# A change to a kernel

A Trainium2 kernel in Tile. Each change is traced through the code before it is run; then its result is given, and at the end why.

## The inputs

From the reference program:

~~~python
kernel_name = 'mk_gnn_preln_d1_gnn_r8_8262ed'
_drawn_inputs = setup_inputs
def setup_inputs(seed: int=0):
    np.random.seed(seed)
    _w = jnp.asarray
    def _rec_inputs():
        import jax
        import jax.numpy as jnp
        _gk = jax.random.key(seed)
        x = -0.0002117 + 1 * jax.random.normal(jax.random.fold_in(_gk, 1), (6250, 512), jnp.float32)
        src = jax.random.randint(jax.random.fold_in(_gk, 2), (100000,), 0, 6250, jnp.int32)
        dst = jax.random.randint(jax.random.fold_in(_gk, 3), (100000,), 0, 6250, jnp.int32)
        _o = jnp.argsort(dst, stable=True)
        src = src[_o]
        dst = dst[_o]
        return (x, src, dst)
    x, src, dst = _rec_inputs()
    def _L0_gnn_setup():
        import jax, jax.numpy as jnp
        import numpy as np
        N = 6250
        E = 20000
        D = 512
        H = 512
        NEG_SLOPE = 0.01
        def _cheb_norm(src, dst, n):
            deg = jax.ops.segment_sum(jnp.ones((src.shape[0],), jnp.float32), src, num_segments=n)
            dinv = jnp.where(deg > 0, jax.lax.rsqrt(jnp.maximum(deg, 1.0)), 0.0)
            return -dinv[src] * dinv[dst]
        def _cheb_conv(x, src, dst, norm, W0, W1, b):
            def prop(h):
                return jax.ops.segment_sum(h[src] * norm[:, None], dst, num_segments=x.shape[0])
            out = x @ W0
            tx1 = prop(x)
            out = out + tx1 @ W1
            return out + b
        def _layer_norm(x, gamma, beta, eps=1e-05):
            mu = jnp.mean(x, axis=-1, keepdims=True)
            var = jnp.mean(jnp.square(x - mu), axis=-1, keepdims=True)
            return (x - mu) * jax.lax.rsqrt(var + eps) * gamma + beta
        key = jax.random.key(seed)
        ks = jax.random.split(key, 8)
        s_in = 1.0 / np.sqrt(D)
        s_h = 1.0 / np.sqrt(H)
        x = jax.random.normal(ks[0], (N, D), jnp.float32)
        edge_index = jax.random.randint(ks[1], (2, E), 0, N, dtype=jnp.int64)
        return {'x': x, 'W1_0': jax.random.normal(ks[2], (D, H), jnp.float32) * s_in, 'W1_1': jax.random.normal(ks[3], (D, H), jnp.float32) * s_in, 'b1': jnp.zeros((H,), jnp.float32), 'gamma': jnp.ones((H,), jnp.float32), 'beta': jnp.zeros((H,), jnp.float32), 'W2_0': jax.random.normal(ks[4], (H, H), jnp.float32) * s_h, 'W2_1': jax.random.normal(ks[5], (H, H), jnp.float32) * s_h, 'b2': jnp.zeros((H,), jnp.float32), 'edge_index': edge_index}
    _L0_gnn_all = _L0_gnn_setup()
    _L0_gnn_in = {k: v for k, v in _L0_gnn_all.items() if k in ('W1_0', 'W1_1', 'b1', 'gamma', 'beta', 'W2_0', 'W2_1', 'b2')}
    del _L0_gnn_all
    return {'x': x, 'src': src, 'dst': dst, 'L0_gnn_W1_0': _L0_gnn_in['W1_0'], 'L0_gnn_W1_1': _L0_gnn_in['W1_1'], 'L0_gnn_b1': _L0_gnn_in['b1'], 'L0_gnn_gamma': _L0_gnn_in['gamma'], 'L0_gnn_beta': _L0_gnn_in['beta'], 'L0_gnn_W2_0': _L0_gnn_in['W2_0'], 'L0_gnn_W2_1': _L0_gnn_in['W2_1'], 'L0_gnn_b2': _L0_gnn_in['b2']}
def setup_inputs(seed=0):
    import zlib
    import numpy as np
    out = dict(_drawn_inputs(seed))
    spreads = {'L0_gnn_b1': (0.0, 0.1),
     'L0_gnn_gamma': (1.0, 0.2),
     'L0_gnn_beta': (0.0, 0.1),
     'L0_gnn_b2': (0.0, 0.1)}
    factors = {}
    for name, (base, spread) in spreads.items():
        noise = np.random.default_rng([zlib.crc32(name.encode()), seed]).standard_normal(out[name].shape)
        drawn = base * np.exp(spread * noise) if base else spread * noise
        out[name] = jnp.asarray(drawn.astype(out[name].dtype))
    for name, factor in factors.items():
        out[name] = (out[name] * factor).astype(out[name].dtype)
    return out
~~~

## The kernel

This version passes the check below. Parts that the changes do not touch are left out, as marked.

~~~python
import math
from contextlib import ExitStack
from itertools import zip_longest
import concourse.bass as bass
import concourse.tile as tile
from concourse import mybir
from concourse._compat import with_exitstack
F32 = mybir.dt.float32
BF = mybir.dt.bfloat16
I32 = mybir.dt.int32
U8 = mybir.dt.uint8
AF = mybir.ActivationFunctionType
OP = mybir.AluOpType
# ... lines 14 to 18 left out
P = 128
# ... lines 20 to 23 left out
Q = 32
NQ = P // Q
STEP = 3
DRIFT = 32
RE = 14
RAW = 76
PAD = 16
LATE = 3
AHEAD_OF = 27
JOIN = 12
FIRST = 4
# ... lines 35 to 40 stand in the diff
    slots, prev, last = list(range(lent)), [-1] * lent, {}
    size = most
    while len(slots) < 2 * chunks:
        for k in range(size):
# ... lines 45 to 54 stand in the diff
    KD = D // P
    for lo in range(0, P, Q):
        of = bass.AP(tensor=w.tensor, offset=w.offset + (lo // Q) * P * D, ap=[[D, Q], [Q * D, KD], [1, D]])
        nc.sync.dma_start(t[lo : lo + Q], of)
@with_exitstack
def gnn_kernel(
    ctx: ExitStack,
# ... lines 62 to 74 left out
):
    nc = tc.nc
    N, D = x.shape
    E = src.shape[0]
    NB = -(-N // P)
# ... lines 80 to 82 left out
    KD = D // P
    NC = -(-E // P)
    NG = -(-NC // P)
    TAIL = E % P
    NU = -(-NC // STEP)
    NS = -(-NU // NQ)
    unit = [max(0, NU - NQ * (NS - g)) for g in range(NS + 1)]
    rows = [min(P, N - i * P) for i in range(NB)]
    LAST = 18
    W = D + PAD
    const = ctx.enter_context(tc.tile_pool(name="const", bufs=1))
    dram = ctx.enter_context(tc.tile_pool(name="dram", bufs=1, space=bass.MemoryType.DRAM))
    def dup(ap, n):
        return bass.AP(tensor=ap.tensor, offset=ap.offset, ap=[[0, n], [1, ap.shape[0]]])
    tab = [dram.tile([n, w], F32, name=f"tab{i}") for i, (n, w) in enumerate(((NB * P, W), (N + 1, D)))]
    zero_row = (NB - LATE) * P
    assert N < NB * P
    ident = const.tile([P, P], F32, name="ident")
    iota_r = const.tile([P, P], F32, name="iota_r")
    ones = const.tile([P, 1], F32, name="ones")
    eps = const.tile([P, 1], F32, name="eps")
    root_eps = const.tile([P, 1], F32, name="root_eps")
    dinv = const.tile([P, NB], F32, name="dinv")
    ndinv = const.tile([P, NB], F32, name="ndinv")
    sdinv = const.tile([P, NB], F32, name="sdinv")
    root = const.tile([P, NB], F32, name="root")
    ln = const.tile([P, 2, NB], F32, name="ln")
    dlx = const.tile([P, 1 + STEP * NQ * NS + 1], F32, name="dlx")
    first = const.tile([P, NQ * NS + 1], F32, name="first")
    node_of = const.tile([P, NS], F32, name="node_of")
    minus = const.tile([P, 1], F32, name="minus")
# ... lines 114 to 118 left out
    sidx = const.tile([P, NC], I32, name="sidx")
    w_sb = [const.tile([P, KD, D], F32, name=f"w{i}") for i in range(2)]
# ... lines 121 to 124 left out
    quads = const.tile([P, 4 * P], BF, name="quads")
    src_hi = const.tile([P, RAW], F32, name="src_hi")
    p_id = const.tile([P, 1], F32, name="p_id")
    stay = ExitStack()
    places = stay.enter_context(tc.tile_pool(name="places", bufs=1)).tile([P, RE + NB, W], F32, name="places")
    w_at = NB - 2 * KD
    R = RE + w_at
# ... lines 132 to 140 stand in the diff
    src_i = ep.tile([EP, EJ], I32, name="src_i")
    diff = ep.tile([P, P], F32, name="diff")
    FG = NC // P - (E % (P * P) == 0)
    chunks = [ep.tile([P, NG, P], I32, name=name) for name in ("src_c", "dst_c")]
    def load_chunks(t, ids, lo, hi):
        nc.sync.dma_start(t[:, lo:hi, :], ids[lo * P * P : hi * P * P].rearrange("(g c e) -> c g e", c=P, e=P))
# ... lines 147 to 165 left out
    def load_x(i0, n):
        t = places[:, RE + i0 : RE + i0 + n, :D]
        full = sum(r == P for r in rows[i0 : i0 + n])
        if full:
            nc.sync.dma_start(t[:, :full, :],
                              x[i0 * P : (i0 + full) * P, :].rearrange("(i p) d -> p i d", p=P))
        for lo, hi in parts(rows[i0 + n - 1]) if full < n else ():
            at = (i0 + full) * P
            nc.sync.dma_start(t[lo:hi, full, :], x[at + lo : at + hi, :])
# ... lines 175 to 209 left out
    nc.gpsimd.iota(iota_r, pattern=[[1, P]], base=0, channel_multiplier=0,
                   allow_small_or_imprecise_dtypes=True)
# ... lines 212 to 223 left out
    with tc.tile_pool(name="turn_ps", bufs=1, space=bass.MemoryType.PSUM) as wps:
        with tc.issue_after(made.ins), tc.issue_after(rooted.ins):
            copied, turned = turn_src(wps, f, 0, 1)
    raw, issued, begun = FIRST, 0, []
    def gather_raw(after=None):
        nonlocal issued
        while issued < min(raw, X + RE + NB):
# ... lines 231 to 238 left out
            if after is not None:
                tc.add_manual_dep(got.ins, after.ins.name,
# ... lines 241 to 245 left out
    def open_to(t, after=None):
# ... lines 247 to 279 left out
    def turn_rest(wps):
        turn_src(wps, chunks[0].bitcast(F32)[:, 1:], 1, NG)
    def turn_dst(wps):
        with tc.issue_after(copied.ins):
            low = ep.tile([P, P], I32, name="low")
            nc.vector.tensor_single_scalar(low, chunks[0][:, 0, :], P - 1, op=OP.bitwise_and)
            nc.vector.tensor_copy(src_lo, low)
            nc.vector.tensor_copy(pick[:, :QUADS], ident[:, :QUADS])
            nc.vector.memset(dlx[:, 0:1], 0.0)
            nc.vector.memset(dlx[:, 1 + NC :], float(N))
        turned = chunks[1].bitcast(F32)
        nc.vector.tensor_scalar_add(turned, chunks[1], 1.0)
        dl_ps = wps.tile([P, NG * P], F32, name="dl_ps")
        for g in range(NG):
# ... lines 294 to 300 stand in the diff
        for q in range(NQ):
            for g, n in ((0, 1), (1, NS - 1)):
                at = STEP * (unit[g] + q)
                nc.tensor.matmul(row_ps[q * Q : (q + 1) * Q, g : g + n], last.to_broadcast([P, Q]),
                                 dlx[:, at : at + STEP * NQ * (n - 1) + 1 : STEP * NQ], start=True, stop=True)
        p_i = ep.tile([P, 1], I32, name="p_i")
        p_j = ep.tile([P, 1], F32, name="p_j")
        nc.vector.tensor_copy(p_i, p_id)
        nc.vector.tensor_single_scalar(p_i, p_i, Q - 1, op=OP.bitwise_and)
        nc.vector.tensor_copy(p_j, p_i)
        nc.vector.tensor_scalar(node_of, row_ps, p_j, None, op0=OP.add)
        nc.vector.tensor_scalar_mul(minus, last, -1.0)
        high = ep.tile([P, RAW], I32, name="high")
        nc.vector.tensor_single_scalar(high, sidx[:, :RAW], 7, op=OP.arith_shift_right)
        nc.vector.tensor_copy(src_hi, high)
    some = [*groups[:6], (groups[6][0], NB - LAST - groups[6][0])]
# ... lines 317 to 322 left out
    both = ep.tile([P, NB, 2, 2], F32, name="both")
    with tc.tile_pool(name="deg", bufs=1) as dp, tc.tile_pool(name="onehot", bufs=2) as ohp, tc.tile_pool(
        name="deg_ps", bufs=1, space=bass.MemoryType.PSUM
    ) as dps:
# ... lines 327 to 339 left out
        for g in range(EJ // (2 * GJ)):
# ... lines 341 to 362 left out
            if g in (1, 2):
                with tc.tile_pool(name="turn_ps", bufs=3 - g, space=bass.MemoryType.PSUM) as wps:
# ... lines 365 to 371 left out
    with tc.tile_pool(name="fold", bufs=1) as dp, tc.tile_pool(
        name="fold_ps", bufs=1, space=bass.MemoryType.PSUM
    ) as dps:
# ... lines 375 to 380 left out
        some = dp.tile([P, NB], F32, name="some")
        nc.vector.tensor_scalar_max(root, deg, 1.0)
        nc.scalar.activation(root, root, AF.Sqrt)
        nc.vector.tensor_single_scalar(some, deg, 0.0, op=OP.is_gt)
# ... lines 385 to 387 left out
    for i0, n in others:
# ... lines 389 to 397 left out
        nc.vector.tensor_copy(places[:, RE + i0 : RE + i0 + n, D : D + 1], dinv[:, cols, None])
        make_table(i0, n)
    early = NB - LAST
    nc.sync.dma_start(tab[0][: early * P, D : D + 1].rearrange("(i p) o -> p i o", p=P), dinv[:, :early, None])
    nc.vector.tensor_mul(sc[:, 0, :], rs_all, dinv)
    nc.vector.tensor_mul(sc[:, 1, :], nb_all, dinv)
    edges.close()
    unseen = const.tile([1, 1], I32, name="unseen")
    n_unseen = usual_path(tc, locals())
    stay.close()
    with tc.If(n_unseen > 0):
        general_path(tc, x, src, dst, bias1, bias2, gam, bet, w_sb, (W1_1, W1_0), (W2_1, W2_0), dinv, ndinv, ident, iota_r,
# ... lines 410 to 423 stand in the diff
    UN = STEP * P * N / E
    mean = [UN * u for u in unit[:NS]] + [N]
    drift = [0] + [DRIFT] * (NS - 2) + [min(DRIFT, int(mean[NS - 1]) - (NB - 1) * P - 1), 0]
    assert drift[NS - 1] >= Q // 2
    inside = []
    for i, r in enumerate(rows):
        some = [g for g in range(NS) if mean[g] - drift[g] <= i * P + r and mean[g + 1] + drift[g + 1] > i * P]
        inside.append(range(some[0], some[-1] + 1))
    with ExitStack() as es:
        pool = es.enter_context(tc.tile_pool(name="main", bufs=2))
        psum = es.enter_context(tc.tile_pool(name="main_ps", bufs=2, space=bass.MemoryType.PSUM))
        es.enter_context(tc.manual_schedule(engines={PE, POOL, SP}))
        is_lo, found, looked, gathered, ahead = [], 0, 0, X + places.shape[1], 0
        behind, behind_rows, summed, members = {}, {}, {}, []
        own_h, own_x, agg, placed, started, pre, late, theres = {}, {}, {}, {}, {}, {}, {}, {}
        SHIFTED = D - D % P
        lidx = pool.tile([P, NC - SHIFTED], I32, name="lidx", bufs=1)
        eidx = pool.tile([P, AHEAD_OF], I32, name="eidx", bufs=1)
# ... lines 442 to 454 stand in the diff
            k = layer * NC + t
            return lent[k] if k < X else places[:, slot(k), :D]
        def gather_to(layer, summed_to):
            nonlocal gathered
            t = gathered
            while t < NC and prev[layer * NC + t] < layer * NC + summed_to:
                own_scale = layer == 0 and t >= RAW
                nc.gpsimd.indirect_dma_start(
                    out=places[:, slot(t), :] if own_scale else zr(layer, t), out_offset=None,
                    in_=x if layer == 0 and t < RAW else tab[layer],
                    in_offset=bass.IndirectOffsetOnAxis(
                        ap=lidx[:, t - SHIFTED : t - SHIFTED + 1] if layer and t >= SHIFTED else sidx[:, t : t + 1], axis=0))
# ... lines 467 to 486 left out
        def find(tag):
# ... lines 488 to 494 left out
            is_lo.append(pool.tile([P, D], F32, name="xt").rearrange("p (j e) -> p j e", j=4))
            nc.vector.tensor_scalar(is_lo[-1], ps, p_id, None, op0=OP.is_equal)
            found += 4
        def look_up(tag):
# ... lines 499 to 501 left out
            at_lo = psum.tile([P, 4, P], F32, name=tag)
            at = looked
            assert at + 4 <= gathered
            where = is_lo.pop(0)
            for j in range(4):
                nc.tensor.matmul(at_lo[:, j, : 2 * NB], where[:, j, :], sc.rearrange("p k b -> p (k b)"),
                                 start=True, stop=True)
            is_hi = pool.tile([P, D], F32, name="t")[:, : 4 * NB].rearrange("p (j b) -> p j b", j=4)
            nc.vector.tensor_tensor(is_hi, src_hi[:, at : at + 4, None].to_broadcast([P, 4, NB]),
                                    iota_r[:, None, :NB].to_broadcast([P, 4, NB]), op=OP.is_equal)
            both = pool.tile([P, D], F32, name="h", bufs=HELD)[:, : 8 * NB].rearrange("p (j k b) -> p j k b", j=4, k=2)
            nc.vector.tensor_tensor(both, at_lo[:, :, : 2 * NB].rearrange("p j (k b) -> p j k b", k=2),
                                    is_hi[:, :, None, :].to_broadcast([P, 4, 2, NB]), op=OP.mult)
            ac = pool.tile([P, 4, 2], F32, name="ac", bufs=4)
            nc.vector.tensor_reduce(ac, both, AX.X, OP.add)
            for j in range(4):
                nc.scalar.activation(zr(0, at + j), zr(0, at + j), AF.Relu, bias=ac[:, j, 1:2], scale=ac[:, j, 0:1])
            looked += 4
        def load_h(layer, i, to):
            own_h[i] = to
            of, r = tab[layer], rows[i]
            pitch = of.shape[1]
            start = of.offset + (i * P + (layer == 1 and i >= NB - LATE)) * pitch
            if r < P:
                nc.vector.memset(to, 0.0)
            for k, n, m in ((0, r // Q, Q), (r // Q, 1, r % Q)):
                for lo in range(0, P if n * m else 0, Q):
                    at = start + k * Q * pitch + (lo // Q) * P
# ... lines 530 to 542 stand in the diff
            for lo, hi in parts(rows[i]):
                nc.sync.dma_start(own_x[i][lo:hi], x[i * P + lo : i * P + hi, :])
        def products(u_ps, hT, w, r, start, stop, some=range(KD)):
            for kc in some:
                nc.tensor.matmul(u_ps[:r], hT[:, kc, :r], w[:, kc, :], start=(start and kc == 0),
                                 stop=(stop and kc == KD - 1))
        def load_early(layer, i):
            if i > min(EARLY):
                load_h(layer, i, pool.tile([P, D], F32, name="pre", bufs=len(EARLY) - 1))
            else:
                load_h(layer, i, lent[0] if layer else pool.tile([P, D], F32, name="xt"))
            if layer == 0 and i >= NB - LATE:
# ... lines 555 to 563 stand in the diff
            if layer == 0:
                nc.vector.tensor_add(pre[i][:r], u_ps[:r], bias1[:r])
            else:
                nc.vector.scalar_tensor_tensor(u_ps[:r], u_ps[:r], root[:r, i : i + 1], bias2[:r], op0=OP.mult, op1=OP.add)
# ... lines 568 to 575 stand in the diff
            same = sum(len(c) == STEP for c in chunk)
            for q, k in ((0, same), (same, n - same)):
                assert k < 2 or len(chunk[q]) == len(chunk[q + k - 1])
                if k > 0:
# ... lines 580 to 587 stand in the diff
            if not some:
                return None
            ps = psum.tile([P, LATE, P], F32, name="hT_ps")
            ones_of = sel.bitcast(BF).rearrange("p q s (e w) -> p q s e w", w=2)
            for q in some:
                t, n = chunk[q][0], len(chunk[q])
                for bs in (range(2), range(2, LATE)):
                    w = len(bs)
                    hot = pool.tile([P, D], F32, name="t").bitcast(BF)[:, : n * w * P].rearrange(
                        "p (k b e) -> p k b e", k=n, b=w)
                    nc.vector.tensor_tensor(hot, e_src[:, t : t + n, bs[0] : bs[-1] + 1, None].to_broadcast([P, n, w, P]),
                                            iota_r[:, None, None, :].to_broadcast([P, n, w, P]), op=OP.is_equal)
                    for b in bs:
                        for k in range(n):
                            nc.tensor.matmul(ps[:, b, q * Q : (q + 1) * Q], hot[:, k, b - bs[0], :], ones_of[:, q, k, :, 1],
                                             start=(k == 0), stop=(k == n - 1))
            cnt = pool.tile([P, D], F32, name="h", bufs=HELD)[:, : LATE * P].rearrange("p (b e) -> p b e", b=LATE)
            w = len(some) * Q
            nc.vector.tensor_copy(cnt[:, :, :w], ps[:, :, :w])
            return cnt
        def scale(sel, chunk, of=(0, NQ)):
            at = chunk[0][0]
            start = max(chunk[of[0]][0], RAW)
            end = chunk[min(of[1], len(chunk)) - 1][-1] + 1
            if end <= start:
                return
            each = sel.rearrange("p q s e -> p (q s) e")
            cut = sorted({start, end} | {t for t in range(start + 1, end) if slot(t) != slot(t - 1) + 1})
            for lo, hi in zip(cut, cut[1:]):
                v = each[:, lo - at : hi - at, :]
                k = slot(lo)
                last = nc.vector.tensor_tensor(
                    v, v, places[:, k : k + hi - lo, D : D + 1].to_broadcast([P, hi - lo, Q]), op=OP.mult)
            return last
        def sums(layer, g, sel, chunk, cnt=None, some=None, opens=True, closes=True):
# ... lines 623 to 627 left out
            if some is None:
                some = [(s, q) for s in range(STEP) for q in range(n) if s < len(chunk[q])]
            for s, q in some:
                rows_of = zr(layer, chunk[q][s])
                to = ps[q * Q : (q + 1) * Q, :]
                members.append(nc.tensor.matmul(
                    to, sel[:, q, s, :], rows_of, start=(s == 0),
                    stop=(s == len(chunk[q]) - 1 and (cnt is None or chunk[q][0] >= AHEAD_OF))))
            for b in range(LATE if cnt is not None else 0):
                r = rows[NB - LATE + b]
                for q in range(n):
                    if chunk[q][0] < AHEAD_OF:
                        members.append(nc.tensor.matmul(ps[q * Q : (q + 1) * Q, :], cnt[:r, b, q * Q : (q + 1) * Q],
# ... lines 641 to 654 stand in the diff
                                                    -(1.0 + i * P), op0=OP.subtract, op1=OP.is_equal)
            return there
        def place(layer, i, some):
            r = rows[i]
            ps = psum.tile([P, KD, P], F32, name="hT_ps")
            there = theres.pop(i) if i in theres else spots(i, some)
            all_of = []
            for kc in range(KD):
                for t, g in zip(there, some):
                    m = Q * (unit[g + 1] - unit[g])
# ... lines 665 to 671 stand in the diff
            r = rows[END]
            at = pool.tile([P, D], F32, name="xt")[:, :r]
            nc.vector.tensor_scalar_add(at, iota_r[:, :r], 1.0 + END * P)
            ps = psum.tile([P, D], F32, name="u_ps")[:, :r]
            nc.tensor.matmul(ps, ones.to_broadcast([P, P]), own_row.pop(0)[:, :r], start=True, stop=True)
            for g, t in end_there.items():
                m = Q * (unit[g + 1] - unit[g])
                nc.vector.scalar_tensor_tensor(t[:m], at[:m], node_of[:m, g : g + 1], ps[:m], op0=OP.is_equal,
                                               op1=OP.mult)
# ... lines 681 to 687 stand in the diff
                    nc.tensor.matmul(placed[END][:, kc, :r], agg[g][:m, kc * P : (kc + 1) * P], end_there[g][:m],
                                     start=(g == inside[END][0] and kc == 0),
                                     stop=(g == inside[END][-1] and kc == KD - 1))
        def end_block(layer):
            r = rows[END]
            aT = pool.tile([P, KD, P], F32, name="hT", bufs=1)
            ps = placed.pop(END)
            for lo in range(0, KD, KD // 2):
                nc.vector.tensor_copy(aT[:, lo : lo + KD // 2, :r], ps[:, lo : lo + KD // 2, :r])
            return aT
        def end_products(aT):
            r = rows[END]
            o = pool.tile([P, D], F32, name="t")
            own = pre.pop(END)
            for lo in range(0, D, D // 2):
                cols = slice(lo, lo + D // 2)
                u_ps = psum.tile([P, D], F32, name="u_ps")[:, : D // 2]
# ... lines 705 to 712 left out
        def finish(layer, i, v):
# ... lines 714 to 728 left out
            nc.scalar.activation(sd[:r], mv[:r, 1:2], AF.Sqrt, bias=eps[:r])
# ... lines 730 to 732 left out
            nc.vector.scalar_tensor_tensor(v, v, rs[:r], bet[:r], op0=OP.mult, op1=OP.add)
            t = late[i] if i in late else pool.tile([P, D], F32, name="t")
            nc.scalar.activation(t[:r], v, AF.Copy, scale=sdinv[:r, i : i + 1])
            behind_rows[0] = nc.vector.scalar_tensor_tensor(t[:r], v, dinv[:r, i : i + 1], t[:r], op0=OP.mult, op1=OP.max)
            at = i * P + (i in late)
            for lo, hi in parts(r):
                nc.sync.dma_start(tab[1][at + lo : at + hi, :], t[lo:hi])
# ... lines 740 to 749 stand in the diff
            if i not in started:
                started[i] = psum.tile([P, D], F32, name="u_ps")
                begun.add(i)
            products(started[i], aT, w1, rows[i], i in begun and some[0] == 0, some[-1] == KD - 1, some)
            if some[-1] == KD - 1:
                begun.discard(i)
                finish(layer, i, started.pop(i))
        def dense(layer, i, hT, aT):
            if hT is not None:
                own_part(layer, i, hT)
            second(layer, i, aT)
        def check():
# ... lines 762 to 772 left out
                    ps = psum.tile([P, D], F32, name="u_ps")[0:1, :num]
# ... lines 774 to 777 left out
            of = pool.tile([P, D], F32, name="xt")[0:1, :]
# ... lines 779 to 781 left out
            of = pool.tile([P, D], F32, name="xt")[0:1, :]
# ... lines 783 to 791 left out
            for j, (lo, hi) in enumerate(halves):
                up = pool.tile([P, D], F32, name="xt")[:, : P - 1]
                nc.vector.tensor_sub(up, ident[:, 1:], ident[:, : P - 1])
                ps = psum.tile([P, D], F32, name="u_ps")[: P - 1, : hi - lo]
                nc.tensor.matmul(ps, up, dlx[:, 1 + lo : 1 + hi], start=True, stop=True)
                ok = pool.tile([P, D], F32, name="xt")[: P - 1, : hi - lo]
                nc.vector.tensor_single_scalar(ok, ps, 0.0, op=OP.is_lt)
                nc.vector.tensor_reduce(unsorted[: P - 1, j : j + 1], ok, AX.X, OP.add)
                yield
            ps = psum.tile([P, D], F32, name="u_ps")[0:1, 0:1]
            for j in range(2):
                nc.tensor.matmul(ps, unsorted[: P - 1, j : j + 1], ones[: P - 1, 0:1], start=(j == 0), stop=(j == 1))
            nc.vector.tensor_copy(wrong[:, n : n + 1], ps)
            n += 1
# ... lines 806 to 812 stand in the diff
            look_up("u_ps")
            find("ps")
        for layer in range(2):
            if layer == 1:
# ... lines 817 to 823 stand in the diff
                    load_turned(nc, w_late[:, 1], W2_0)
                if layer == 0 and g == NS - 4:
                    nc.sync.dma_start(w_late[:, 0], W2_1.rearrange("(k p) d -> p k d", p=P))
                if layer == 0:
                    look_up("hT_ps")
# ... lines 829 to 834 stand in the diff
                        for k, hT, aT in rest:
                            dense(layer, k, hT, aT)
                        rest = []
                    while inside[at_i].stop <= g:
                        due.append((at_i, turn(layer, at_i, rest)))
                        rest = []
# ... lines 841 to 861 stand in the diff
                        if g > 0 and chunk[0][0] < AHEAD_OF:
                            order.enter_context(tc.issue_after(behind_rows[0].ins))
                        cnt = count_late(sel, chunk)
                if g < NS - 2:
# ... lines 866 to 871 stand in the diff
                        half = [[(s, q) for s in range(STEP) for q in range(at, at + NQ // 2)] for at in (0, NQ // 2)]
                        step = [half[0][:-2], half[0][-2:], half[1]]
                    else:
                        step = [[(s, q) for q in range(NQ)] for s in range(STEP)]
                    sums(layer, g, sel, chunk, None, step[0] + step[1], True, False)
                    second(layer, *due.pop())
                    sums(layer, g, sel, chunk, None, step[2], False, True)
                if layer == 0 and g == 12:
                    own_row[0] = pool.tile([P, D], F32, name="xt")
                    nc.vector.tensor_scalar_mul(own_row[0][:, : rows[END]], ident[:, : rows[END]], ndinv[:, END : END + 1])
                if layer == 0 and g == 13:
                    end_matrices()
                if layer == 0 and g == 1:
                    assert STEP * unit[g + 1] >= X
                    load_rest(3)
                    for k in range(AHEAD):
                        load(0, k)
                    load_rest(4)
                if layer == 0 and g == NS - 16:
                    with tc.issue_after(scaled.ins):
                        shift(0, SHIFTED)
                        shift(SHIFTED, NC)
# ... lines 894 to 900 stand in the diff
                    if g < NS - JOIN - 1:
                        left.append((k, hT, aT))
                    else:
                        dense(layer, k, hT, aT)
                if layer == 0:
                    look_up("hT_ps")
                    find("hT_ps")
                    if g >= NS // 2:
                        next(checking, None)
                for k, at in EARLY.items():
# ... lines 911 to 917 stand in the diff
                        started[NB - 1] = psum.tile([P, D], F32, name="u_ps")
                        nc.tensor.matmul(started[NB - 1][:r], ident[:r, :r], pre[NB - 1][:r], start=True, stop=False)
                    if layer == 0:
                        gather_ahead(STEP * unit[g + 1])
                    assert i == NB - 2 and inside[i].stop < NS
                    aT = turn(layer, i)
                    if layer == 0:
                        with tc.issue_after(behind[1].ins), tc.issue_after(scaled.ins), tc.issue_after(behind_rows[0].ins):
                            scale(*chosen[g + 1], (0, NQ // 2))
                    last, at = chosen.pop(g + 1)
                    assert len(at) == NQ and min(len(c) for c in at) > 1
                    head = [(s, q) for s in range(STEP) for q in range(NQ // 2)][:-1]
                    one = [(STEP - 1, NQ // 2 - 1)] + [(s, NQ - 1) for s in range(len(at[NQ - 1]))]
                    two = [(s, NQ // 2) for s in range(STEP)]
# ... lines 932 to 954 left out
def general_path(tc, x, src, dst, bias1, bias2, gam, bet, w_sb, w_first, w_late, dinv, ndinv, ident, iota_r, eps,
# ... lines 956 to 958 left out
    N, D = x.shape
    E = src.shape[0]
    NB = -(-N // P)
    NC = -(-E // P)
    EP = 125
    EJ = E // EP
    KD = D // P
    NS = NC + NB - 1
    NG = -(-NS // P)
    TAIL = NC * P - E
    rows = [min(P, N - i * P) for i in range(NB)]
    const = ctx.enter_context(tc.tile_pool(name="g_const", bufs=1))
    ones = const.tile([P, P], F32, name="g_ones")
# ... lines 972 to 975 left out
    dram = ctx.enter_context(tc.tile_pool(name="g_dram", bufs=1, space=bass.MemoryType.DRAM))
# ... lines 977 to 981 left out
    w_sb = list(w_sb)
    for k, w in enumerate(w_late):
        w_sb.append(const.tile([P, KD, D], F32, name=f"w_late{k}"))
# ... lines 985 to 987 left out
    sidx = const.tile([P, NG * P], I32, name="sidx_g")
# ... lines 989 to 991 left out
    ep = edges.enter_context(tc.tile_pool(name="g_edges", bufs=1))
# ... lines 993 to 1016 left out
    with tc.tile_pool(name="step_ps", bufs=1, space=bass.MemoryType.PSUM) as sps:
# ... lines 1018 to 1021 left out
        at = ep.tile([P, 2, NB], F32, name="at")
# ... lines 1023 to 1030 left out
        full = ep.tile([P, NB], F32, name="full")
# ... lines 1032 to 1034 left out
        nc.vector.scalar_tensor_tensor(n_st, n_st, 1.0, full, op0=OP.add, op1=OP.mult)
# ... lines 1036 to 1050 left out
        wide = [P, NG, NB]
# ... lines 1052 to 1086 left out
    def products(pool, psum, h, r, i, wz, wu, table, add):
        hT_ps = psum.tile([P, KD, P], F32, name="hT_ps")
        for kc in range(KD):
            nc.tensor.transpose(hT_ps[:, kc, :r], h[:r, kc * P : (kc + 1) * P], ident[:r, :r])
        hT = pool.tile([P, KD, P], F32, name="hT")
        nc.scalar.activation(hT[:, :, :r], hT_ps[:, :, :r], AF.Copy)
        z_ps = psum.tile([P, D], F32, name="z_ps")
        u_ps = psum.tile([P, D], F32, name="u_ps")
# ... lines 1095 to 1101 left out
    with tc.tile_pool(name="l1", bufs=2) as pool, tc.tile_pool(
# ... lines 1103 to 1115 left out
    with tc.tile_pool(name="group", bufs=1) as gp, tc.tile_pool(
        name="group_ps", bufs=1, space=bass.MemoryType.PSUM
    ) as gps:
        with tc.If(n_off > 0):
            hi_f = gp.tile([EP, EJ], F32, name="hi_f")
            before = gp.tile([P, P], F32, name="before")
            place = gp.tile([P, NB], F32, name="place")
# ... lines 1123 to 1149 left out
    with tc.tile_pool(name="rows", bufs=3) as rp, tc.tile_pool(
# ... lines 1151 to 1168 left out
    def propagate(table, tag):
        with tc.tile_pool(name=f"p{tag}", bufs=4) as pool, tc.tile_pool(
            name=f"p{tag}_ps", bufs=4, space=bass.MemoryType.PSUM
        ) as psum:
            blocks = ()
            for t in range(NS):
                if t % LOADED == 0:
                    n = min(LOADED, NS - t)
                    _, blocks = nc.values_load_multi_w_load_instructions(
# ... lines 1178 to 1184 left out
                sel = pool.tile([P, P], F32, name="sel")
# ... lines 1186 to 1192 left out
    with tc.tile_pool(name="l2", bufs=3) as pool, tc.tile_pool(
# ... lines 1194 to 1221 left out
def kernel(**inputs):
# ... lines 1223 to 1229 left out
    for name in _INS:
        a = _np.ascontiguousarray(inputs[name])
        arrays[f"in_{name}_dram"] = a
        args.append(nc.dram_tensor(f"in_{name}_dram", a.shape, _mybir.dt.from_np(a.dtype), kind="ExternalInput").ap())
    for i, (shape, dtype) in enumerate(_OUTS):
        dt = _mybir.dt.from_np(_np.dtype(dtype))
        args.append(nc.dram_tensor(f"out_{i}_dram", shape, dt, kind="ExternalOutput").ap())
# ... lines 1237 to 1241 left out
~~~

## The check

Each version is built for the chip and then run in the instruction-level simulator with its race detector on. The run must end, and the outputs must be finite and agree with the reference within bounds. A version can fail by a data race, a semaphore race, a deadlock, NaN or inf, wrong values, a read of memory that it has not written, or a refusal by the build. The simulator fills memory that was never written with NaN and refuses most reads of bytes that still belong to an earlier tile. Tile gives a tile its slot at its first write; tiles of one tag take their slots in the order in which the code first writes them, while other ready work may be reordered; a deadlock over slots is found when the kernel is built.

## Change 1, to the kernel above

~~~diff
--- before.py
+++ after.py
@@ -35,6 +35,9 @@
 SPREAD = 16
 WIDE = 35
 NARROW = 26
+DROP = 8
+NEAR = 18
+FAR = (9, 4)
 def parts(r):
     return [(lo, hi) for lo, hi in ((0, r - r % 16), (r - r % 16, r)) if lo < hi]
 def ring(chunks, lent, most, full):
@@ -45,10 +48,8 @@
             prev.append(last.get(k, -1))
             last[k] = len(slots)
             slots.append(k)
-        if size == most:
-            size = full
-        elif len(slots) > most + 2 * full:
-            size -= 2 if size > WIDE else 3 if size > NARROW and len(slots) > chunks + full else 0
+        layer, at = divmod(len(slots), chunks)
+        size = full if chunks - at > 3 * full else max(NARROW if layer else WIDE, size - DROP)
     return slots[: 2 * chunks], prev[: 2 * chunks]
 def load_turned(nc, t, w):
     D = w.shape[1]
@@ -132,9 +133,6 @@
     w_late = places[:, R:, :D].rearrange("p (i k) d -> p i k d", i=2)
     lent = [t[:, k, :] for t in w_sb for k in range(KD)] + [bias1, bias2, gam, bet]
     X = len(lent)
-    nodes_ps = stay.enter_context(tc.tile_pool(name="nodes_ps", bufs=1, space=bass.MemoryType.PSUM)).tile(
-        [P, D], F32, name="nodes_ps")
-    assert NQ * NS + 1 <= D - P
     edges = ctx.enter_context(ExitStack())
     edges.enter_context(tc.manual_schedule(engines={SP}))
     ep = edges.enter_context(tc.tile_pool(name="edges", bufs=1))
@@ -294,7 +292,7 @@
             nc.tensor.transpose(dl_ps[:, g * P : (g + 1) * P], turned[:, g, :], ident)
         nc.scalar.activation(dlx[:, 1 : 1 + NC], dl_ps[:, :NC], AF.Copy)
         last = ident[:, P - 1 : P]
-        first_ps = nodes_ps[:, : NQ * NS + 1]
+        first_ps = wps.tile([P, NQ * NS + 1], F32, name="first_ps")
         nc.tensor.matmul(first_ps, last.to_broadcast([P, P]), dlx[:, 0 : STEP * NQ * NS + 1 : STEP], start=True, stop=True)
         nc.vector.tensor_copy(first, first_ps)
         row_ps = wps.tile([P, NS], F32, name="row_ps")
@@ -410,14 +408,14 @@
                      eps, out)
 def usual_path(tc, have):
     nc = tc.nc
-    (x, out, tab, root, ndinv, sidx, dlx, iota_r, w_sb, W2_1, W2_0, w_late, ident, eps, ones, first, nodes_ps, node_of, minus,
+    (x, out, tab, root, ndinv, sidx, dlx, iota_r, w_sb, W2_1, W2_0, w_late, ident, eps, ones, first, node_of, minus,
      unsorted, dinv, sdinv, bias1, bias2, gam, bet, unseen, unit, N, E, D, NB, NC, NU, NS, KD, rows, places, R,
      load_rest, sc, pick, quads, src_hi, zero_row, p_id, lent, X, src, W) = (
-        have[n] for n in ("x out tab root ndinv sidx dlx iota_r w_sb W2_1 W2_0 w_late ident eps ones first nodes_ps node_of "
+        have[n] for n in ("x out tab root ndinv sidx dlx iota_r w_sb W2_1 W2_0 w_late ident eps ones first node_of "
                           "minus unsorted dinv sdinv bias1 bias2 gam bet unseen unit N E D NB NC NU NS KD rows places "
                           "R load_rest sc pick quads src_hi zero_row p_id lent X src W").split())
     AHEAD = 2
-    HELD = 4
+    HELD = 3
     SOON = range(3, 6)
     EARLY = {NB - 4: NS - 13, NB - 3: NS - 11, NB - 2: NS - 9, NB - 1: NS - 7}
     ACT = mybir.EngineType.Activation
@@ -442,13 +440,15 @@
         e_src = pool.tile([P, AHEAD_OF, LATE], F32, name="e_src", bufs=1)
         END = NB - 1
         end_there = {g: pool.tile([P, rows[END]], F32, name=f"end_there{g}", bufs=1) for g in inside[END]}
-        own_row, begun = {}, set()
+        own_row, begun, loaded = {}, set(), set()
         LATER = places.shape[1] - R
         def together(name, some):
             for one in some[:-1]:
                 tc.add_to_no_dep_group(name, one.ins)
             tc.declare_fence(some[-1].ins, group=name)
-        slots, prev = ring(NC, X, R + LATER, R)
+        slots, prev = ring(NC, X, R + LATER, R - 2)
+        odd_hT = places[:, R - 1, :D].rearrange("p (k i) -> p k i", k=KD)
+        odd_there = places[:, R - 2, :D].rearrange("p (k i) -> p k i", k=KD)
         def slot(k):
             return slots[k]
         def zr(layer, t):
@@ -530,13 +530,14 @@
                     nc.sync.dma_start(to[lo : lo + m, k * P : (k + n) * P].rearrange("i (a d) -> i a d", d=P),
                                       bass.AP(tensor=of.tensor, offset=at, ap=[[pitch, m], [Q * pitch, n], [1, P]]))
         def load(layer, i):
-            if i not in EARLY:
+            if i not in EARLY and (layer, i) not in loaded:
+                loaded.add((layer, i))
                 load_h(layer, i, pool.tile([P, D], F32, name="h", bufs=HELD))
-        def own(layer, i):
+        def own(layer, i, far=False):
             pre[i] = own_h[i]
-            hT = pool.tile([P, KD, P], F32, name="hT", bufs=1)
-            nc.vector.transpose(hT.rearrange("p k (a i) -> p k a i", i=Q),
-                                own_h.pop(i).rearrange("p (a k d) -> p k a d", a=NQ, d=Q))
+            hT = odd_hT if far and i % 2 else pool.tile([P, KD, P], F32, name="hT", bufs=1)
+            behind[4] = nc.vector.transpose(hT.rearrange("p k (a i) -> p k a i", i=Q),
+                                            own_h.pop(i).rearrange("p (a k d) -> p k a d", a=NQ, d=Q))
             return hT
         def load_x(i):
             own_x[i] = pool.tile([P, D], F32, name="xt")
@@ -555,9 +556,9 @@
                 late[i] = own_h[i]
             if layer == 1:
                 load_x(i)
-        def own_part(layer, i, hT, name="an_ps", bufs=1):
+        def own_part(layer, i, hT, name="an_ps"):
             r = rows[i]
-            u_ps = psum.tile([P, D], F32, name=name, bufs=bufs)
+            u_ps = psum.tile([P, D], F32, name=name)
             for kc in range(KD):
                 nc.tensor.matmul(u_ps, hT[:, kc, :], (w_late[:, 1] if layer else w_sb[1])[:, kc, :],
                                  start=(kc == 0), stop=(kc == KD - 1))
@@ -568,8 +569,8 @@
                 nc.vector.tensor_add(pre[i][:r], u_ps[:r], own_x.pop(i)[:r])
         def choose(g):
             at, n = unit[g], unit[g + 1] - unit[g]
-            node = nodes_ps[:, D - P :].rearrange("p (q e) -> p q e", q=NQ)
-            nc.vector.tensor_tensor(node[:, :n, :], nodes_ps[:, at : at + n, None].to_broadcast([P, n, Q]),
+            node = pool.tile([P, NQ, Q], F32, name="node", bufs=1)
+            nc.vector.tensor_tensor(node[:, :n, :], first[:, at : at + n, None].to_broadcast([P, n, Q]),
                                     iota_r[:, None, :Q].to_broadcast([P, n, Q]), op=OP.add)
             sel = pool.tile([P, NQ, STEP, Q], F32, name="sel", bufs=3)
             chunk = [range(STEP * (at + q), min(STEP * (at + q + 1), NC)) for q in range(n)]
@@ -580,8 +581,8 @@
                     w = len(chunk[q])
                     of = dlx[:, 1 + chunk[q][0] : 2 + chunk[q][0]]
                     of = bass.AP(tensor=of.tensor, offset=of.offset, ap=[of.ap[0], [STEP, k], [1, w], [0, Q]])
-                    nc.vector.tensor_tensor(sel[:, q : q + k, :w, :], of,
-                                            node[:, q : q + k, None, :].to_broadcast([P, k, w, Q]), op=OP.is_equal)
+                    behind[3] = nc.vector.tensor_tensor(sel[:, q : q + k, :w, :], of,
+                                                                    node[:, q : q + k, None, :].to_broadcast([P, k, w, Q]), op=OP.is_equal)
             return sel, chunk
         def count_late(sel, chunk):
             some = [q for q, c in enumerate(chunk) if c[0] < AHEAD_OF]
@@ -641,14 +642,16 @@
                                                         late[NB - LATE + b][:r], start=False, stop=(b == LATE - 1)))
             if closes:
                 together(f"sums{layer}_{g}", members)
-                wide = layer == 0 and g < SOON.stop + 2 and g % 2
+                wide = 3 * layer <= g < NS - NEAR and g % 2
                 agg[g] = pool.tile([P, D], F32, name="pre" if wide else "agg", bufs=3)
                 w = D // 2 if g == NS - 1 else D
                 for lo in range(0, D, w):
                     nc.scalar.activation(agg[g][: n * Q, lo : lo + w], ps[: n * Q, lo : lo + w], AF.Copy)
-        def spots(i, some):
+        def spots(i, some, far=False):
             r = rows[i]
-            there = [pool.tile([P, P], F32, name="there", bufs=3) for _ in some]
+            assert len(some) <= 3
+            there = [odd_there[:, k, :] if far and i % 2 else pool.tile([P, P], F32, name="there", bufs=3)
+                     for k in range(len(some))]
             for t, g in zip(there, some):
                 m = Q * (unit[g + 1] - unit[g])
                 behind[1] = nc.vector.tensor_scalar(t[:m, :r], iota_r[:m, :r], node_of[:m, g : g + 1],
@@ -665,7 +668,7 @@
                     all_of.append(nc.tensor.matmul(ps[:, kc, :r], agg[g][:m, kc * P : (kc + 1) * P], t[:m, :r],
                                                    start=(g == some[0]), stop=(g == some[-1])))
             together(f"place{layer}_{i}", all_of)
-            aT = pool.tile([P, KD, P], F32, name="aT", bufs=1)
+            aT = pool.tile([P, KD, P], F32, name="aT")
             behind[2] = nc.vector.tensor_copy(aT[:, :, :r], ps[:, :, :r])
             return aT
         def end_matrices():
@@ -681,7 +684,7 @@
         def place_end(some):
             r = rows[END]
             if END not in placed:
-                placed[END] = psum.tile([P, KD, P], F32, name="an_ps", bufs=1)
+                placed[END] = psum.tile([P, KD, P], F32, name="an_ps")
             for g in some:
                 m = Q * (unit[g + 1] - unit[g])
                 for kc in range(KD):
@@ -740,10 +743,10 @@
         def turn(layer, i, left=()):
             if layer == 1 and i not in EARLY:
                 load_x(i)
-            if i + AHEAD < NB:
-                load(layer, i + AHEAD)
             for k, hT, aT in left:
                 dense(layer, k, hT, aT)
+            for k in range(i, min(i + AHEAD + 1, NB)):
+                load(layer, k)
             return place(layer, i, inside[i])
         def second(layer, i, aT, some=range(KD)):
             w1 = w_late[:, 0] if layer else w_sb[0]
@@ -806,7 +809,7 @@
             ok = pool.tile([P, D], F32, name="xt")[0:1, 0:1]
             nc.vector.tensor_reduce(ok, wrong[:, :n], AX.X, OP.add)
             nc.vector.tensor_single_scalar(unseen, ok, 0.0, op=OP.is_gt)
-        checking = check()
+        checking, scaled = check(), None
         find("ps")
         find("ps")
         for k in range(2):
@@ -817,7 +820,7 @@
                 gathered = AHEAD_OF
                 for i in range(AHEAD):
                     load(layer, i)
-            i, chosen, left = 0, {}, []
+            i, chosen, left, done, far_left = 0, {}, [], set(), []
             for g in range(NS - 1):
                 gather_to(layer, STEP * unit[g])
                 if layer == 0 and g == NS // 2:
@@ -829,6 +832,7 @@
                     find("hT_ps")
                     assert looked >= min(RAW, STEP * unit[g + 1])
                 due = []
+                far = FAR[layer] <= g < NS - NEAR
                 def finished():
                     at_i, rest = i, left
                     if g == NS - JOIN or inside[at_i].stop > g:
@@ -841,21 +845,48 @@
                         at_i += 1
                     return at_i, []
                 soon = layer == 0 and g in SOON
-                if not soon:
+                if far and left:
+                    far_left, left = [[k, g - 1, aT, hT] for k, hT, aT in left], []
+                if g == NS - NEAR:
+                    for k, _, aT, hT in far_left:
+                        if layer == 1 and k not in own_x:
+                            load_x(k)
+                        dense(layer, k, hT or own(layer, k), aT)
+                    far_left = []
+                if not (soon or far):
                     i, left = finished()
                 if g == NS - 2 and layer == 0:
                     assert i >= NB - LATE and gathered == NC
                     gather_ahead(STEP * unit[g])
                 sel, chunk = chosen.pop(g) if g in chosen else choose(g)
-                if layer == 0:
+                def scale_for(k, some):
                     with ExitStack() as order:
                         for ins in behind.values():
                             order.enter_context(tc.issue_after(ins.ins))
-                        scaled = scale(sel, chunk)
+                        done.add(k)
+                        return scale(*some)
+                if layer == 0 and g not in done:
+                    scaled = scale_for(g, (sel, chunk))
                 with ExitStack() as order:
                     if layer == 1 and g == 0:
                         order.enter_context(tc.issue_after(behind_rows[0].ins))
-                    chosen[g + 1] = choose(g + 1)
+                    for k in range(g + 1, g + (3 if far else 2)):
+                        if layer == 0 and far and k == g + 2:
+                            scaled = scale_for(g + 1, chosen[g + 1])
+                        if k not in chosen:
+                            chosen[k] = choose(k)
+                if far:
+                    k = i
+                    while inside[k].stop <= g:
+                        if k not in theres:
+                            theres[k] = spots(k, inside[k], True)
+                        k += 1
+                    for one in far_left:
+                        if one[1] == g - 1 and one[3] is None:
+                            one[3] = own(layer, one[0], True)
+                            if layer == 1:
+                                load_x(one[0])
+                    prepared = [behind[3], behind[1]] + ([scaled] if layer == 0 else []) + ([behind[4]] if 4 in behind else [])
                 cnt = None
                 if layer == 1:
                     with ExitStack() as order:
@@ -866,6 +897,22 @@
                     sums(layer, g, sel, chunk, cnt)
                     if soon:
                         i, left = finished()
+                    if far:
+                        with ExitStack() as order:
+                            for ins in prepared:
+                                order.enter_context(tc.issue_after(ins.ins))
+                            for k, _, aT, hT in [one for one in far_left if one[1] <= g - 2]:
+                                if layer == 1 and k not in own_x:
+                                    load_x(k)
+                                dense(layer, k, hT, aT)
+                            far_left = [one for one in far_left if one[1] > g - 2]
+                            while inside[i].stop < g:
+                                far_left.append([i, g, place(layer, i, inside[i]), None])
+                                i += 1
+                        k = i
+                        while inside[k].stop <= g + 1:
+                            load(layer, k)
+                            k += 1
                 else:
                     assert len(due) == 1 and due[0][0] == NB - 3 and all(len(c) == STEP for c in chunk)
                     if layer:
@@ -894,7 +941,7 @@
                 if layer == 0:
                     look_up("hT_ps")
                     find("hT_ps")
-                if g < NS - JOIN - 1 and inside[i].stop <= g + 1:
+                if not far and g < NS - JOIN - 1 and inside[i].stop <= g + 1 and i not in theres:
                     theres[i] = spots(i, inside[i])
                 for k, aT in due:
                     hT = None if k in EARLY else own(layer, k)
@@ -911,7 +958,7 @@
                     if g == at - 2:
                         load_early(layer, k)
                     if g == at:
-                        own_part(layer, k, own(layer, k), "u_ps", 2)
+                        own_part(layer, k, own(layer, k), "u_ps")
                 if g == NS - 2:
                     if layer == 0:
                         r = rows[NB - 1]
~~~

### Trace

**Step 1. Inventory, in diff order.**
- Constants DROP, NEAR, FAR are added. `ring` gets a new rule for round sizes.
- `nodes_ps` (one PSUM bank) goes. `first_ps` becomes a `wps` tile, and the tuple of names loses `nodes_ps`.
- `HELD` falls from 4 to 3, which sets the slots of SBUF tag "h".
- `loaded` is added. `ring` is called with `R - 2`, and `odd_hT` and `odd_there` view `places` slots R-1 and R-2.
- `load` skips repeats. `own` may write `odd_hT` and records `behind[4]`.
- `own_part` and `place_end` use "an_ps" with the pool's 2 buffers. `choose` reads `first` and writes a new SBUF tile "node".
- `wide` covers more odd g. `spots` may use `odd_there`. "aT" goes to 2 buffers.
- `turn` now runs the left-over `dense` calls before its loads, which cover i to i+2.
- The main loop gets a `far` mode for layer 0 from g=9 and layer 1 from g=4, up to g=47. The call at `at` drops its bufs argument.

**Step 2. Numbers.** NB=49, NC=782, NU=261, NS=66, KD=4. unit = 0, 1, 5, 9, 13, 17, ... R=14+41=55, `places` has 63 slots, LATER=8, X=12, RAW=76.
mean[g]=96g-72, with drift 32, for g from 1 to 64. So inside[0]=range(0,3), inside[1]=range(1,4), inside[2]=range(3,6), inside[3]=range(4,7), inside[4]=range(5,8). Three members each, so `assert len(some) <= 3` holds there.

**Step 3. Does `ring` still keep slots 53 and 54 free for the odd views?** The first round is 63 long, after the 12 lent entries, so length becomes 75. Rounds of 53 follow up to 658, then 45, 37, 35, 35 reach 810, which is layer 1, at=28, size 53 again. No size after the first exceeds 53. Slots 53 and 54 hold only chunks 65 and 66, which g=6 reads (units 21 to 24, chunks 63 to 74). `FAR[0]` is 9, so the first odd view is written after that reader in code. Both use tile `places`, whose accesses Tile tracks. Clean.

**Step 4. PSUM.** Before: ps 2, u_ps 2, hT_ps 2, an_ps 1, nodes_ps 1. After: 2+2+2+2 = 8 banks, assuming the unseen line of `sums` uses "ps". In `turn_dst`, dl_ps is 3584 bytes (2 banks), and first_ps and row_ps take one each: four banks, as many as three plus nodes_ps with one buffer. Which g calls `turn_dst` is left out.

**Step 5. Is `first` written before `choose` reads it?** `nc.vector.tensor_copy(first, first_ps)` fills all 265 columns. `choose` then reads `first[:, at : at + n]` in SBUF with `iota_r` in SBUF, both from partition 0. Values equal those formerly read from PSUM. Settled by that copy.

**Step 6. SBUF space.** "h" loses 2048 bytes, "aT" gains 2048, "node" adds 512. Several const tiles are left out, so no total can be formed; growth is 512 bytes.

**Step 7. Are three "h" slots enough while look-ups still run?** Two kinds of tile share tag "h" in layer 0: the loads, and `both = pool.tile([P, D], F32, name="h", bufs=HELD)` in `look_up`.
How long does a load hold its slot? `own` sets `pre[i] = own_h[i]`, and `own_part` then executes `nc.vector.tensor_add(pre[i][:r], u_ps[:r], bias1[:r])`. The slot is therefore held at least until `dense` runs for that block.

**Step 8. Count of look-ups.** There are two before the loop (looked=8), then three per g: at the top, before `spots`, and at the end.
- g=0: 12, 16, 20
- g=1: 24, 28, 32
- g=2: 36, 40, 44
- g=3: 48, 52, 56

The assert needs 12g+3 at the top and the count gives 12g+12, so the count fits the code. The middle look-up of g=3 scales chunks 48 to 51.

**Step 9. Trace of "h" by hand.**
- g=1: `for k in range(AHEAD): load(0, k)` takes slots for blocks 0 and 1. Later `both` tiles use the third slot and free it after `tensor_reduce`.
- g=2: inside[0].stop is 3, so nothing is placed.
- g=3: the top look-up uses the third slot. g is in `SOON`, so `finished()` runs after `sums`. `turn(0, 0, [])` executes `for k in range(i, min(i + AHEAD + 1, NB)): load(layer, k)`. Blocks 0 and 1 are in `loaded`; block 2 takes the third slot. Live: blocks 0, 1, 2.
- g=3, middle look-up: `both` asks for a fourth tile. With HELD=4 there was one. With HELD=3 a slot must be released, and block 0 is the earliest candidate.

**Step 10. When can block 0 be released?** At the end of g=3, `own(0, 0)` transposes it, and the block is appended to `left`, since g < NS-JOIN-1. The next use is in g=4. That g is also in `SOON`, so `if not (soon or far)` is false and `dense` for block 0 runs inside `turn(0, 1, left)`, after `sums(layer, 4, ...)`.
PE is under `manual_schedule(engines={PE, POOL, SP})`, so its products for block 0 stand behind the matmuls of `sums` for g=4.

**Step 11. Does `sums` of g=4 need the blocked look-up?** Its chunks are 3·13=39 to 3·17-1=50. Chunks 48, 49 and 50 are rescaled in place by `nc.scalar.activation(zr(0, at + j), ..., bias=ac[:, j, 1:2], scale=ac[:, j, 0:1])`, and `ac` is reduced from exactly that `both`. The cycle closes:
- `both` for 48..51 waits for block 0's "h" slot;
- that slot waits for `own_part` of block 0;
- its PE products wait behind `sums` of g=4;
- `sums` of g=4 waits for the activations that read `ac`, hence for `both`.

Could `both` be written before block 2's load? No: first writes of one tag follow code order, and the load precedes the look-up. Blocks 1 and 2 are finished later still, so neither offers another way out.

**Step 12. Does the new order in `turn` rescue it?** It moves loads after the left-over `dense` calls, which limits the loads alone to three at g=4. At g=3 `left` is empty, so nothing is freed before block 2 loads. The cycle stands.

**Step 13. Remaining places, briefly.** Odd g from 3 in layer 1 put `agg` in tag "pre". The late rows there are last read for chunks below 27, g≤2, so the 3*layer bound fits. Far-mode places come at stop+1, so agg[g-6] is read by g-2, before agg[g] needs its slot. `scaled` starts as None but is set at g=0, since `scale_for` always runs there. No other cycle appears in these places.

**Step 14. Weighing.** The circle in step 11 holds on every schedule that keeps PE order and tag order, and slot deadlocks are found at the build, before any value is computed. A space refusal over 512 bytes is only possible. The forecast is a deadlock over the slots of tag "h", at the middle look-up of g=3 in layer 0.

Verdict before the run: it deadlocks (chance of passing: 5 in 100).

### Result

The version deadlocked.

~~~text
DeadlockException: Deadlock detected!
Tile hT_1869 (needed by I-1870, InstStreamTranspose from kernel.py::539) is waiting for a slot of tag 'hT' (without tag= or offset=, a tile's tag is its name) of pool 'main' (bufs=1); all of that tag's slots are held by hT_1709.
Tile t_1771 (needed by I-1772, InstTensorTensor from kernel.py::510) is waiting for a slot of tag 't' (without tag= or offset=, a tile's tag is its name) of pool 'main' (bufs=2); all of that tag's slots are held by t_1689, t_1716.
Tile node_2143 (needed by I-2144, InstTensorTensor from kernel.py::573) is waiting for a slot of tag 'node' (without tag= or offset=, a tile's tag is its name) of pool 'main' (bufs=1); all of that tag's slots are held by node_2063.
Tile sel_2065 (needed by I-2066, InstTensorTensor from kernel.py::584) is waiting for a slot of tag 'sel' (without tag= or offset=, a tile's tag is its name) of pool 'main' (bufs=3); all of that tag's slots are held by sel_1647, sel_1787, sel_1943.
Tile there_2001 (needed by I-2004, InstTensorScalarPtr from kernel.py::657) is waiting for a slot of tag 'there' (without tag= or offset=, a tile's tag is its name) of pool 'main' (bufs=3); all of that tag's slots are held by there_1703, there_1704, there_1705.
Tile h_1691 (needed by I-1692, InstTensorTensor from kernel.py::513) is waiting for a slot of tag 'h' (without tag= or offset=, a tile's tag is its name) of pool 'main' (bufs=3); all of that tag's slots are held by h_1443, h_1448, h_1664.
Tile hT_ps_1726 (needed by I-1727, InstMatmult from kernel.py::493) is waiting for a slot of tag 'hT_ps' (without tag= or offset=, a tile's tag is its name) of pool 'main_ps' (bufs=2); all of that tag's slots are held by hT_ps_1684, hT_ps_1711.
If the tiles on a line above must be live at the same time, raise bufs= for their tag or give some of them another tag.
  line 1284, in kernel: with _tile.TileContext(nc) as tc:
~~~

## Trying a fix

Steps 9 to 11 found it: h_1443, h_1448 and h_1664 are blocks 0, 1 and 2 in the three slots of "h", and h_1691 is `both` of the middle look-up at g=3. A repair must leave a slot for look-ups; loading less ahead costs no space, unlike `HELD = 4`.

~~~diff
--- before.py
+++ after.py
@@ -746,5 +746,5 @@
             for k, hT, aT in left:
                 dense(layer, k, hT, aT)
-            for k in range(i, min(i + AHEAD + 1, NB)):
+            for k in range(i, min(i + AHEAD + (looked >= RAW), NB)):
                 load(layer, k)
             return place(layer, i, inside[i])
~~~

At g=3 only blocks 0 and 1 are held, so `both` for chunks 48 to 51 has the third slot. At g=4 block 2 takes it; the next `both` waits for block 0, whose `dense` follows `sums` of chunks 39 to 50, all scaled already. From g=6 `looked` is 76 and three loads return. Far mode holds three blocks at most. SBUF space, 512 bytes above the old kernel, and left-out lines remain the risk. Chance of passing: 72 in 100.

The patched version passed the check.

The run confirms that with one load fewer ahead the slots of "h" suffice, space included; the patched version was not run on a chip. The patch cures the fault at its source. It gives up some early loading: block 2 is asked for at g=4 instead of g=3, block 3 at g=6 instead of g=4. That `looked` keeps its value in layer 1 rests on left-out lines. `cnt` in `count_late` shares the tag and needed no edit.

## Why change 1 failed

The rule is Tile's first-write order within a tag, together with the code's PE order: a look-up cannot pass an earlier load of its tag, nor can a block's `dense` pass the matmuls of `sums` before it. The starting kernel's `HELD = 4` protected these lines by giving `both` a fourth slot. The waiting lines for "hT", "sel", "there" and "node" fit as consequences.

On a chip. The build stops while the instructions are being ordered, so no program exists and nothing reaches a chip.

The trace in hindsight. The forecast was right. Step 11 decided it, on the tag count of steps 9 and 10.

Step 13 is false in "is set at g=0, since `scale_for` always runs there": `scale` returns None when `end <= start`, and with `RAW` = 76 this holds through g=6 (chunks 63 to 74). The first scaled instruction comes at g=7 (chunks 75 to 86), still before far mode at g=9.

Step 4 leaned on an unseen line of `sums` for tag "ps", and step 6 could form no total. The first run stopped on slots; the patched version, which leaves the number and size of these tiles as they were, passed, so both memories suffice.

To carry over. When a change lowers the slots of a tag that long-lived loads share with short-lived scratch, count the loads live at each scratch request, and check whether every release that could free a slot stands behind ordered work that needs that scratch's result.
